# A change to a kernel

A Trainium2 kernel in raw Bass. Each change is traced through the code before it is run; then its result is given, and at the end why.

## The inputs

The reference program's inputs, by name, type and shape:

~~~text
L0_attn_hidden_states: float32 [4, 256, 512]
L0_attn_Wq: float32 [4096, 512]
L0_attn_Wk: float32 [1024, 512]
L0_attn_Wv: float32 [1024, 512]
L0_attn_Wo: float32 [512, 4096]
L0_attn_Wg: float32 [4096, 512]
L0_attn_Win: float32 [32, 512]
L0_attn_dt_bias: float32 [32]
L0_attn_A_log_bias: float32 [32]
L0_attn_gnorm_w: float32 [128]
L0_ffn_w_gate: float32 [1376, 512]
L0_ffn_w_up: float32 [1376, 512]
L0_ffn_w_down: float32 [512, 1376]
L0_c: float32 [4, 512]
L0_wmod: float32 [512, 3072]
~~~

## The kernel

This version passes the check below. Parts that the changes do not touch are left out, as marked.

~~~python
from contextlib import ExitStack
import concourse.bass as bass
from concourse import mybir
ALU = mybir.AluOpType
ACT = mybir.ActivationFunctionType
F32 = mybir.dt.float32
F32R = mybir.dt.float32r
P = 128
B, L, HID = 4, 256, 512
H, KVH, D = 32, 8, 128
CHUNK = 128
INTER = 1376
EPS = 1e-5
GRP = H // KVH
KT = HID // P
NT = B * L // P
CPB = L // CHUNK
IT = -(-INTER // P)
HALF = B * L // 2
assert CHUNK == P and D == P and CPB == 2 and HALF == 512 and GRP == 4 and NT == 8
# ... lines 21 to 33 stand in the diff
def split_lo(engine, lo, full, hi):
    return engine.tensor_tensor(lo, full, hi.bitcast(F32), ALU.subtract)
# ... lines 36 to 39 left out
def build(nc, x_in, cT_in, wmod_in, wq_in, wg_in, wkv_in, wo_in, win_in, rows_in, gnorm_in,
          wgu_in, wd_in, cst_in, out):
    modrow = nc.dram_tensor("modrow", (2, B * HID), F32, kind="Internal").ap()
    gT_dram = nc.dram_tensor("gT_dram", (H, B * L), F32, kind="Internal").ap()
    with ExitStack() as outer:
        def sb(name, shape, dt=F32):
            return outer.enter_context(nc.sbuf_tensor(name, shape, dt))
        cst = sb("cst", [P, C_TRI])
        x1 = sb("x1", [P, NT, HID])
        hT_hi = sb("hT_hi", [P, KT, B * L], F32R)
        hT_lo = sb("hT_lo", [P, KT, B * L], F32R)
# ... lines 51 to 74 stand in the diff
        self.ps = banks
        self.stats_done = sem("stats_done")
# ... lines 77 to 85 left out
    def vector_stats(self, dve, t):
        nc = self.nc
        nc.vector.bn_stats(self.stats[:, t], self.x1[:, t]).then_inc(self.stats_done, 1)
        dve.wait_ge(self.stats_done, t + 1)
        nc.vector.bn_aggr(self.mv[:, t], self.stats[:, t]).then_inc(self.mv_done, 1)
    def half(self, i):
        return slice(i * NT // 2, (i + 1) * NT // 2)
    def vector_var(self, dve, i):
        dve.wait_ge(self.mv_done, (i + 1) * NT // 2)
        self.nc.vector.tensor_scalar(self.var[:, self.half(i)], self.mv[:, self.half(i), 1], EPS, None,
                                     ALU.add).then_inc(self.var_done, 1)
    def scalar_rstd(self, act, i):
        nc, var = self.nc, self.var[:, self.half(i)]
        act.wait_ge(self.var_done, i + 1)
        nc.scalar.activation(var, var, ACT.Ln).then_inc(self.lnvar_done, 1)
        act.wait_ge(self.lnvar_done, i + 1)
        nc.scalar.activation(self.rstd[:, self.half(i)], var, ACT.Exp, scale=-0.5)\
            .then_inc(self.rstd_done, 1)
# ... lines 104 to 110 stand in the diff
        self.nc.vector.tensor_scalar(self.xn_of(t), self.x1[:, t], self.mv[:, t, 0:1],
                                     self.rstd[:, t:t + 1], ALU.subtract, ALU.mult)\
# ... lines 113 to 123 left out
    def scalar_modulate(self, act, t):
# ... lines 125 to 128 left out
        for k in range(KT):
            last = self.nc.scalar.activation(self.hf[:, t % 2, k], self.bank(t)[:, k], ACT.Identity,
                                             bias=self.shift[:, k, b:b + 1],
                                             scale=self.scale[:, k, b:b + 1])
        last.then_inc(self.hf_done, 1)
    def vector_split(self, dve, t, with_lo=True):
        hi, lo = self.hT_hi[:, :, t * P:(t + 1) * P], self.hT_lo[:, :, t * P:(t + 1) * P]
        dve.wait_ge(self.hf_done, t + 1)
        split_hi(self.nc.vector, hi, self.hf[:, t % 2]).then_inc(self.hi_done, 1)
        if with_lo:
            dve.wait_ge(self.hi_done, t + 1)
            split_lo(self.nc.vector, lo, self.hf[:, t % 2], hi).then_inc(self.lo_done, 1)
    def pool_split_lo(self, pool, t):
# ... lines 142 to 156 stand in the diff
        def ps(name):
            return ctx.enter_context(nc.psum_tensor(name, [P, HALF], F32))
        def sem(name):
            return ctx.enter_context(nc.semaphore(name))
        wq_hi, wq_lo = (sb(n, [P, GRP, KT, D], F32R) for n in ("wq_hi", "wq_lo"))
        wg_hi, wg_lo = (sb(n, [P, GRP, KT, D], F32R) for n in ("wg_hi", "wg_lo"))
# ... lines 163 to 165 left out
        raw_kv, raw_o = sb("raw_kv", [P, KT, 2 * D]), sb("raw_o", [P, GRP, HID])
        qT = sb("qT", [P, 2, GRP, HALF])
        sg = sb("sg", [P, 2, GRP, HALF])
        dec = sb("dec", [P, 2, GRP, CPB, CHUNK])
        kr = sb("kr", [P, 2, CPB, D])
# ... lines 171 to 174 left out
        vw = sb("vw", [P, GRP, D])
        state = sb("state", [P, GRP, D])
        prob = sb("prob", [P, GRP, CHUNK])
        sq, sq_hi, sq_lo = sb("sq", [P, HALF]), sb("sq_hi", [P, HALF], F32R), sb("sq_lo", [P, HALF], F32R)
        rms = sb("rms", [P, HALF])
        z = sb("z_att", [P, GRP, CHUNK])
        z_hi, z_lo = sb("z_hi", [P, GRP, CHUNK], F32R), sb("z_lo", [P, GRP, CHUNK], F32R)
        sig = sb("sig", [P, HALF])
# ... lines 183 to 187 left out
        ps_q, ps_g, ps_kv, ps_s, ps_y, ps_st, ps_ss, ps_o = (
            ps(n) for n in ("ps_q", "ps_gt", "ps_kv", "ps_s", "ps_y", "ps_st", "ps_ss", "ps_o"))
        silu_c = sb("silu_c", [P, KT * B])
        win, win_hi, win_lo = (w[:].rearrange("p (k h) -> p k h", k=KT) for w in (q_cos, sq_hi, sq_lo))
        rows = prob[:, 1, 0:2 * H].rearrange("p (r h) -> p r h", r=2)
# ... lines 193 to 199 left out
        hf = dec[:, 1].rearrange("p (s h) c i -> p s (h c) i", s=2)
        wmod = {SA: qT[:, 1], CA: sg[:, 1]}
        mod_rows = sg[0:B, 0, 0:2]
        ps_rows = {SA: ps_q[0:B], CA: ps_g[0:B]}
# ... lines 204 to 206 left out
        ps_zT = ps_gT = [ps_st, ps_ss]
        wmod[GA] = raw_o
        wmod[GB] = [raw_kv[:, 0:2].rearrange("p k d -> p (k d)"),
                    raw_kv[:, 2:4].rearrange("p k d -> p (k d)"),
                    raw_q[:].rearrange("p k d -> p (k d)"), raw_g[:].rearrange("p k d -> p (k d)")]
        wmod[SB], wmod[CB] = qT[:, 0], sg[:, 0]
# ... lines 213 to 222 stand in the diff
        sin_k = cst[:, C_SIN:C_SIN + L].rearrange("p (c d) -> p c d", c=CPB)
        wh_loaded = sem("wh_loaded")
# ... lines 225 to 239 left out
        st_ready = sem("st_ready")
        ss_ready = sem("ss_ready")
        o_ready = sem("o_ready")
# ... lines 243 to 249 left out
        sig_done = sem("sig_done")
        sg_done = sem("sg_done")
# ... lines 252 to 259 left out
        vw_done = sem("vw_done")
        qe_done = sem("qe_done")
        state_done = sem("state_done")
        prob_done = sem("prob_done")
        sq_done = sem("sq_done")
        sqhi_done = sem("sqhi_done")
        sqlo_done = sem("sqlo_done")
        zz_done = sem("zz_done")
        lnss_done = sem("lnss_done")
        rms_done = sem("rms_done")
        z_done = sem("z_done")
        zhi_done = sem("zhi_done")
        zlo_done = sem("zlo_done")
# ... lines 273 to 275 left out
        sums_done = sem("sums_done")
# ... lines 277 to 283 left out
        rows_ready = sem("rows_ready")
# ... lines 285 to 296 left out
        gT_copied = sem("gT_copied")
        gT_stored = sem("gT_stored")
# ... lines 299 to 316 stand in the diff
                if m == GB:
                    for k in range(KT):
                        sp.dma_start(wmod[m][k], wmod_in[m][:, k]).then_inc(mod_loaded[m], 16)
                else:
                    sp.dma_start(wmod[m][:], wmod_in[m]).then_inc(mod_loaded[m], 16)
            def load_head(g, j, first=False):
                if not first:
                    sp.wait_ge(wh_split, g * 4 + j)
# ... lines 325 to 356 left out
            def step(g, t, project, next_batch, next_group):
                if t % 2 == 0 and next_batch:
                    sp.wait_ge(prob_done, g * 8 + (t + 1))
# ... lines 360 to 362 left out
                if next_group and t == 1:
                    sp.wait_ge(wo_split, g + 2)
                    load_o(g + 1)
                if next_group and t == 2:
                    sp.wait_ge(kv_split, g + 1)
                    load_kv(g + 1)
                if not next_group and t == 1:
# ... lines 370 to 384 stand in the diff
            def q_block(g, t, first=False):
                half, j = (t // 4 + 1) % 2, t % 4
# ... lines 387 to 395 left out
            def g_block(g, t, k_from, k_to, first=False):
# ... lines 397 to 405 left out
            def kv_batch(g, b):
# ... lines 407 to 418 left out
            def k_turn(g, b):
                pe.wait_ge(kr_done, g * 4 + (b + 2))
                pe.wait_ge(v_done, g * 4 + (b + 2))
                for c in range(CPB):
                    last = nc.tensor.transpose(ps_kv[:, c * P:(c + 1) * P], kr[:, (b + 1) % 2, c], ident)
                last.then_inc(kt_ready, 1)
            def out_product(g, t):
# ... lines 426 to 435 left out
            def mod_row(m):
                pe.wait_ge(mod_loaded[m], 16 * KT if m == GB else 16)
                for k in range(KT):
                    last = nc.tensor.matmul(ps_rows[m], silu_c[:, k * B:(k + 1) * B], weights(m, k),
                                            start=k == 0, stop=k == KT - 1)
                last.then_inc(rows_ready, 1)
# ... lines 442 to 486 left out
            pe.wait_ge(norm.lo_done, NT // 2)
# ... lines 488 to 491 left out
            pe.wait_ge(norm.lo_done, NT)
            softplus_argument()
            q_block(0, -3)
            softplus_turn()
            g_block(0, -3, 0, KT)
            q_block(0, -2)
            g_block(0, -2, 0, KT)
            pe.wait_ge(ones_done, 1)
# ... lines 500 to 517 stand in the diff
                    for h in range(GRP):
                        nc.tensor.matmul(ps_y[:, h * P:(h + 1) * P], state[:, h], qe[:, b % 2, h],
                                         start=h == 0, stop=False)
# ... lines 521 to 552 stand in the diff
                act.wait_ge(q_ready, g * 8 + (t + 5))
                if not first:
                    act.wait_ge(rope_done, g * 8 + (t + 4))
                nc.scalar.activation(q_sin[0:64], ps_q[64:128, :], ACT.Copy)
                nc.scalar.activation(q_sin[64:128], ps_q[0:64, :], ACT.Copy).then_inc(swap_done, 1)
            def exp_gate(g, t):
                act.wait_ge(g_ready, g * 8 + (t + 5))
                nc.scalar.activation(sig[:], ps_g[:], ACT.Exp, scale=-1.0).then_inc(esig_done, 1)
            def sigmoid(g, t):
                act.wait_ge(cap_done, g * 8 + (t + 5))
                nc.scalar.activation(sig[:], sig[:], ACT.Ln, bias=1.0).then_inc(lsig_done, 1)
                act.wait_ge(lsig_done, g * 8 + (t + 5))
                nc.scalar.activation(sig[:], sig[:], ACT.Exp, scale=-1.0).then_inc(sig_done, 1)
            def exp_g(g, b):
                par = (b + 1) % 2
                act.wait_ge(dec_loaded, g * 64 + 16 * (b + 2))
                nc.scalar.activation(qe[:, par], dec[:, par, :, 1], ACT.Exp).then_inc(expg_done, 1)
            def decays(g, b):
# ... lines 571 to 579 left out
            def copy_v(g, b):
                act.wait_ge(kv_ready, g * 4 + (b + 2))
                nc.scalar.activation(v[:, (b + 1) % 2],
                                     ps_kv[:].rearrange("p (c d) -> p c d", c=CPB)[:, :, D:2 * D],
                                     ACT.Copy).then_inc(v_done, 1)
            def copy_kT(g, b):
                act.wait_ge(kt_ready, g * 4 + (b + 2))
                nc.scalar.activation(kT[:, (b + 1) % 2], ps_kv[:, 0:CPB * P], ACT.Copy)\
                    .then_inc(kT_done, 1)
# ... lines 589 to 606 left out
            for t in range(-4, 0):
# ... lines 608 to 611 left out
                if t == -2:
                    act.wait_ge(cum_ready, 1)
                    nc.scalar.activation(tok[:, :, 0], ps_z, ACT.Copy, scale=-1.0).then_inc(exp_done, 1)
                    for i in range(2):
                        act.wait_ge(gT_ready, i + 1)
                        nc.scalar.activation(gT[i], ps_gT[i][0:H], ACT.Copy).then_inc(gT_copied, 1)
                sigmoid(0, t)
                if t == -4:
                    copy_kT(0, -1)
                    for i in range(2):
                        act.wait_ge(zT_ready, i + 1)
                        nc.scalar.activation(zT[i], ps_zT[i][0:H], ACT.Copy).then_inc(zT_copied, 1)
                    act.wait_ge(chain, CHAIN_ABS)
                    nc.scalar.activation(za, za, ACT.Exp, scale=-1.0).then_inc(exp_done, 1)
                if t == -2:
                    act.wait_ge(chain, CHAIN_DIFF)
                    nc.scalar.activation(zs, zs, ACT.Exp).then_inc(exp_done, 1)
# ... lines 629 to 670 stand in the diff
                dve.wait_ge(wh_loaded, g * 128 + 32 * (j + 1))
                split_hi(nc.vector, wq_hi[:, j], raw_q[:])
                split_hi(nc.vector, wg_hi[:, j], raw_g[:]).then_inc(wh_hi_done, 1)
                dve.wait_ge(wh_hi_done, g * 4 + (j + 1))
                split_lo(nc.vector, wq_lo[:, j], raw_q[:], wq_hi[:, j])
                split_lo(nc.vector, wg_lo[:, j], raw_g[:], wg_hi[:, j]).then_inc(wh_split, 1)
            def split_kv(g):
                dve.wait_ge(kv_loaded, g * 16 + 16)
                split_hi(nc.vector, wkv_hi[:], raw_kv[:]).then_inc(kv_hi_done, 1)
                dve.wait_ge(kv_hi_done, g + 1)
                split_lo(nc.vector, wkv_lo[:], raw_kv[:], wkv_hi[:]).then_inc(kv_split, 1)
            def split_o_hi(g):
                dve.wait_ge(wo_loaded, g * 16 + 16)
                split_hi(nc.vector, wo_hi[:], raw_o[:]).then_inc(wo_hi_done, 1)
# ... lines 685 to 687 left out
            def copy_scalars(g, b, first=False):
# ... lines 689 to 694 left out
            def rotate_k(g, b):
# ... lines 696 to 705 left out
            def rotate_q_cos(g, t):
                dve.wait_ge(swap_done, g * 8 + (t + 5))
                nc.vector.tensor_tensor(q_cos[:].rearrange("p (b i) -> p b i", b=2),
                                        ps_q[:].rearrange("p (b i) -> p b i", b=2), cosT, ALU.mult)\
                    .then_inc(qcos_done, 1)
            def rotate_q_add(g, t):
                half, j = (t // 4 + 1) % 2, t % 4
                dve.wait_ge(qcos_done, g * 8 + (t + 5))
                dve.wait_ge(qsin_done, g * 8 + (t + 5))
                nc.vector.tensor_tensor(qT[:, half, j], q_cos[:], q_sin[:], ALU.add)\
                    .then_inc(rope_done, 1)
            def cap(g, t):
                dve.wait_ge(esig_done, g * 8 + (t + 5))
                nc.vector.tensor_scalar(sig[:], sig[:], EXP_CAP, None, ALU.min).then_inc(cap_done, 1)
            def gate(g, t):
                half, j = (t // 4 + 1) % 2, t % 4
                dve.wait_ge(sig_done, g * 8 + (t + 5))
                nc.vector.scalar_tensor_tensor(sg[:, half, j], ps_g[:], gnorm[:], sig[:],
                                               ALU.mult, ALU.mult).then_inc(sg_done, 1)
            def add_out(g, t):
                dve.wait_ge(o_ready, g * 8 + (t + 1))
                nc.vector.tensor_tensor(x1[:, (t - 1) % NT], x1[:, (t - 1) % NT], ps_o[:], ALU.add)\
                    .then_inc(sums_done, 1)
# ... lines 729 to 755 left out
            def decay_rates():
                nc.vector.scalar_tensor_tensor(zq, zq, 1.0, zs, ALU.add, ALU.mult).then_inc(chain, 1)
# ... lines 758 to 763 left out
                nc.vector.scalar_tensor_tensor(gdec, tok[:, :, 1], -1.0,
                                               rate.unsqueeze(1).broadcast_to([P, NT, H]),
                                               ALU.mult, ALU.mult).then_inc(chain, 1)
            def chunk_end():
                dve.wait_ge(cum_ready, 1)
                dve.wait_ge(exp_done, 2)
                nc.vector.tensor_tensor(zs, ps_glast, tok[:, :, 0], ALU.add).then_inc(chain, 1)
# ... lines 771 to 791 stand in the diff
            nc.vector.reciprocal(silu_c[:], sig_c).then_inc(siluc_done, 1)
            dve.wait_ge(siluc_done, 2)
            nc.vector.tensor_tensor(silu_c[:], silu_c[:], cT, ALU.mult).then_inc(siluc_done, 1)
            for half in range(2):
# ... lines 796 to 799 left out
                if half == 1:
                    dve.wait_ge(mod_turned, 1)
                    nc.vector.tensor_copy(modT[:, 0], ps_modT[:, 0]).then_inc(modT_done, 1)
# ... lines 803 to 818 left out
            for t in range(-4, 0):
# ... lines 820 to 835 left out
                if t == -3:
                    softplus_series(1)
                    decay_rates()
                    split_head(0, 3)
                if t == -2:
                    chunk_end()
# ... lines 842 to 849 stand in the diff
                    last = nc.vector.scalar_tensor_tensor(
# ... lines 851 to 892 stand in the diff
        @block.gpsimd
        def _(pool):
            def mask(g, b):
                cells = dec[:, (b + 1) % 2].rearrange("p h c i -> p (h c) i")
                pool.wait_ge(expg_done, g * 4 + (b + 2))
                nc.gpsimd.tensor_tensor(cells, cells,
                                        future[:].unsqueeze(1).broadcast_to([P, GRP * CPB, CHUNK]),
                                        ALU.add).then_inc(mask_done, 1)
            def rotate_q_sin(g, t):
                pool.wait_ge(swap_done, g * 8 + (t + 5))
                q2 = q_sin[:].rearrange("p (b i) -> p b i", b=2)
                nc.gpsimd.tensor_tensor(q2, q2, sinT, ALU.mult).then_inc(qsin_done, 1)
# ... lines 905 to 931 left out
            for t in range(-4, 0):
                rotate_q_sin(0, t)
                if t == -4:
                    pool.wait_ge(norm.turned, NT)
                    nc.gpsimd.memset(x1[:], 0.0).then_inc(zeros_done, 1)
# ... lines 937 to 940 left out
            def step(g, t, project, next_batch, next_group):
                b, c = t // 2, t % 2
                if project:
                    rotate_q_sin(g, t)
                if c == 1 and next_batch:
                    weigh_v(g, b)
# ... lines 947 to 954 stand in the diff
        a_hi, a_lo = sb2("a_hi", [P, IT, B * L], F32R), sb2("a_lo", [P, IT, B * L], F32R)
        EARLY = 6
        raw_d = sb2("raw_d", [P, EARLY, HID])
        grow = sb2("grow", [P, B, HID])
        d_loaded = both.enter_context(nc.semaphore("d_loaded"))
        gb_loaded = both.enter_context(nc.semaphore("gb_loaded"))
        with ExitStack() as ctx:
            def sb(name, shape, dt=F32):
# ... lines 963 to 982 stand in the diff
            up_ready = sem("up_ready")
# ... lines 984 to 987 left out
            block = ctx.enter_context(nc.Block())
            def inner_tiles(engine, step):
                step(0, 0, 0, True, True)
                with engine.Fori(0, (IT - 3) // 2) as i:
                    step(i, 2, 1, True, True)
# ... lines 993 to 1013 stand in the diff
                def step(i, per, k, prefetch, next_split):
                    if prefetch:
                        sp.wait_ge(w_split, i * per + (k + 1))
                        load_w(i, per, k + 2, k % 2)
                inner_tiles(sp, step)
            @block.tensor
            def _(pe):
# ... lines 1021 to 1030 left out
                def step(i, per, k, prefetch, next_split):
                    pe.wait_ge(w_split, i * per + (k + 1))
                    for half in range(2):
                        if k == 0:
                            pe.wait_ge(norm.lo_done, (half + 1) * NT // 2)
                        else:
                            pe.wait_ge(prod_done, i * (2 * per) + (2 * k - 1 + half))
                        product(ps_g[half], k % 2, half, 0, gate_ready)
                        product(ps_u[half], k % 2, half, 1, up_ready)
# ... lines 1040 to 1047 stand in the diff
                    for half in range(2):
                        at = i * (2 * per) + (2 * k + half + 1)
# ... lines 1050 to 1055 left out
                        nc.scalar.activation(
                            a_hi[:, bass.ds(i * per + k, 1), half * HALF:(half + 1) * HALF],
                            prod[:, half].unsqueeze(1), ACT.Copy).then_inc(ahi_done, 1)
                inner_tiles(act, step)
            @block.vector
            def _(dve):
                def split_w(i, per, k):
                    s = k % 2
                    count = 16 * (k // 2 + 1)
                    dve.wait_ge(w_loaded[s], i * (8 * per) + count)
# ... lines 1066 to 1086 stand in the diff
                    for half in range(2):
                        at = i * (2 * per) + (2 * k + half + 1)
                        dve.wait_ge(silu_done, at)
                        dve.wait_ge(up_ready, at)
                        nc.vector.tensor_tensor(prod[:, half], ps_u[half][:], prod[:, half], ALU.mult)\
# ... lines 1092 to 1098 left out
        with ExitStack() as ctx:
            def sb(name, shape, dt=F32):
                return ctx.enter_context(nc.sbuf_tensor(name, shape, dt))
            def sem(name):
                return ctx.enter_context(nc.semaphore(name))
# ... lines 1104 to 1116 left out
            block = ctx.enter_context(nc.Block())
# ... lines 1118 to 1124 left out
            def _(act):
                act.wait_ge(d_loaded, 16)
                for k in range(IT):
                    if k == EARLY:
                        act.wait_ge(d2_loaded, 16)
                    nc.scalar.activation(d_hi(k), raw_tile(k), ACT.Copy).then_inc(dhi_done, 1)
# ... lines 1131 to 1218 left out
~~~

## The check

Each version is built for the chip and then run in the instruction-level simulator with its race detector on. The run must end, and the outputs must be finite and agree with the reference within bounds. A version can fail by a data race, a semaphore race, a deadlock, NaN or inf, wrong values, a read of memory that it has not written, or a refusal by the build. The simulator fills memory that was never written with NaN and refuses most reads of bytes that still belong to an earlier tile. The race detector takes semaphore waits and drains, with what follows from them, as order. Queue order serves between TensorE's matmuls and transposes, except in the row-tile case below; on another engine it does not order a compute instruction's write after an earlier compute instruction's read, whatever the distance. It also counts as data races, when nothing orders them, two engines on one PSUM bank and 32-partition quadrant, reads included; two matmuls from different row tiles of one tiling mode into one bank and quadrant; and two Pool instructions in which different Q7 cores both read or both write the same 16 partitions, the cores being counted from each operand's start partition. A wait on an engine's compute instruction covers its earlier compute instructions. Most reads of SBUF or PSUM bytes last written under another tensor's name are refused, padding included.

## Change 1, to the kernel above

~~~diff
--- before.py
+++ after.py
@@ -21,13 +21,14 @@
 C_ID, C_COST, C_SINT, C_COS, C_SIN, C_TRI, C_END = 0, 128, 384, 640, 896, 1152, 1280
 EXP_CAP = 1e18
 MASKED = -1e30
+POOL_TILES = 6
 SERIES, INNER = (13, 11, 9, 7, 5, 3), 3
 CHAIN_ABS = 3
 CHAIN_SQUARE = CHAIN_ABS + 4
 CHAIN_G = CHAIN_SQUARE + 1 + len(SERIES) + 4
 CHAIN_DIFF = CHAIN_G + 1
 CHAIN_END = CHAIN_DIFF + 1
-GUARD_END = 8
+GUARD_END = 4
 SA, CA, GA, SB, CB, GB = range(6)
 def split_hi(engine, hi, full):
     return engine.tensor_copy(hi, full)
@@ -51,24 +52,24 @@
         tok = sb("tok", [P, NT, 3, H])
         modT = sb("modT", [P, 4, KT, B])
         gnorm = sb("gnorm", [P, 1])
+        norm_rows = [sb("stats", [P, NT, 6]), sb("mv", [P, NT, 2]), sb("var", [P, NT]),
+                     sb("rstd", [P, NT])]
         ident = cst[:, C_ID:C_ID + P]
         block_attention(nc, cst, x1, hT_hi, hT_lo, tok, modT, gnorm, ident, modrow, gT_dram,
                         x_in, cT_in, wmod_in, wq_in, wg_in, wkv_in, wo_in, win_in, rows_in,
-                        gnorm_in, cst_in)
-        block_ffn(nc, x1, hT_hi, hT_lo, modT, ident, modrow, x_in, wgu_in, wd_in, out)
+                        gnorm_in, cst_in, norm_rows)
+        block_ffn(nc, x1, hT_hi, hT_lo, modT, ident, modrow, wgu_in, wd_in, out, norm_rows)
 class Norm:
-    def __init__(self, ctx, nc, tag, x1, hT_hi, hT_lo, shift, scale, ident, banks,
-                 in_place, hf):
+    def __init__(self, ctx, nc, tag, rows, x1, hT_hi, hT_lo, shift, scale, ident, banks,
+                 in_place, hf, rows_given=False):
         def sb(name, shape, dt=F32):
             return ctx.enter_context(nc.sbuf_tensor(name + tag, shape, dt))
         def sem(name):
             return ctx.enter_context(nc.semaphore(name + tag))
         self.nc, self.x1, self.hT_hi, self.hT_lo = nc, x1, hT_hi, hT_lo
         self.shift, self.scale, self.ident = shift, scale, ident
-        self.stats = sb("stats", [P, NT, 6])
-        self.mv = sb("mv", [P, NT, 2])
-        self.var = sb("var", [P, NT])
-        self.rstd = sb("rstd", [P, NT])
+        self.stats, self.mv, self.var, self.rstd = rows
+        self.rows_given = rows_given
         self.in_place = in_place
         self.xn = x1 if in_place else sb("xn", [P, 2, HID])
         self.hf = hf
@@ -104,7 +105,7 @@
     def xn_of(self, t):
         return self.xn[:, t if self.in_place else t % 2]
     def vector_normalise(self, dve, t):
-        if t % (NT // 2) == 0:
+        if t % (NT // 2) == 0 and not self.rows_given:
             dve.wait_ge(self.rstd_done, t // (NT // 2) + 1)
         if t >= 2 and not self.in_place:
             dve.wait_ge(self.turned, t - 1)
@@ -142,15 +143,9 @@
         hi, lo = self.hT_hi[:, :, t * P:(t + 1) * P], self.hT_lo[:, :, t * P:(t + 1) * P]
         pool.wait_ge(self.hi_done, t + 1)
         split_lo(self.nc.gpsimd, lo, self.hf[:, t % 2], hi).then_inc(self.lo_done, 1)
-    def vector_all(self, dve):
-        for t in range(NT + 1):
-            if t < NT:
-                self.vector_normalise(dve, t)
-            if t >= 1:
-                self.vector_split(dve, t - 1)
 def block_attention(nc, cst, x1, hT_hi, hT_lo, tok, modT, gnorm, ident, modrow, gT_dram,
                     x_in, cT_in, wmod_in, wq_in, wg_in, wkv_in, wo_in, win_in, rows_in,
-                    gnorm_in, cst_in):
+                    gnorm_in, cst_in, norm_rows):
     with ExitStack() as ctx:
         def sb(name, shape, dt=F32):
             return ctx.enter_context(nc.sbuf_tensor(name, shape, dt))
@@ -213,10 +208,12 @@
         late_rows = dec[0:B, 0].rearrange("p h c i -> p (h c i)")\
             .rearrange("p (m n) -> p m n", m=2)
         gates, gmag = [q_cos[0:B], q_sin[0:B]], sig[0:B]
-        ps_rows.update({GA: ps_q[0:B], GB: ps_g[0:B], SB: ps_kv[0:B], CB: ps_st[0:B]})
-        ps_late_modT = ps_q[:, 0:2 * KT * B].rearrange("p (m k b) -> p m k b", m=2, k=KT)
-        norm = Norm(ctx, nc, "1", x1, hT_hi, hT_lo, modT[:, 0], modT[:, 1], ident,
+        ps_rows.update({GA: ps_q[0:B], GB: ps_g[0:B], SB: ps_kv[0:B], CB: ps_q[0:B]})
+        ps_late_modT = ps_g[:, 0:2 * KT * B].rearrange("p (m k b) -> p m k b", m=2, k=KT)
+        grow, x_again = raw_o, [qT[:, 0], sg[:, 0]]
+        norm = Norm(ctx, nc, "1", norm_rows, x1, hT_hi, hT_lo, modT[:, 0], modT[:, 1], ident,
                     [ps_s, ps_y, ps_st, ps_ss], True, hf)
+        norm2 = Norm(ctx, nc, "2", norm_rows, x1, None, None, None, None, None, None, True, None)
         cosT = cst[:, C_COST:C_COST + L].unsqueeze(1).broadcast_to([P, 2, L])
         sinT = cst[:, C_SINT:C_SINT + L].unsqueeze(1).broadcast_to([P, 2, L])
         cos_k = cst[:, C_COS:C_COS + L].rearrange("p (c d) -> p c d", c=CPB)
@@ -299,18 +296,36 @@
         gates_ready = sem("gates_ready")
         guard = sem("guard")
         rows_stored = sem("rows_stored")
+        ga_loaded = sem("ga_loaded")
+        xa_loaded = [sem(f"xa_loaded{i}") for i in range(2)]
+        scaled = [sem(f"scaled_{n}") for n in ("pool", "dve")]
+        residual = [sem(f"residual_{n}") for n in ("pool", "dve")]
         block = ctx.enter_context(nc.Block())
         def rows_of(t):
             return slice(t % 4 * P, t % 4 * P + P)
         def group_slice(g, b, size):
             g = g + 1 if b == B - 1 else g
             return bass.ds(g * size, size)
-        def groups(engine, step):
+        def groups(engine, step, tail):
             with engine.Fori(0, KVH - 1) as g:
                 for t in range(NT):
                     step(g, t, True, True, True)
             for t in range(NT):
-                step(KVH - 1, t, t < 4, t < NT - 2, False)
+                if t < 4:
+                    step(KVH - 1, t, True, True, False)
+                else:
+                    tail(KVH - 1, t)
+        def add_residual(engine, queue, who, tiles):
+            for t in tiles:
+                n = t if who == 0 else t - POOL_TILES
+                queue.wait_ge(ga_loaded, 16)
+                engine.tensor_tensor(x1[:, t], x1[:, t], grow[:, t // CPB], ALU.mult)\
+                    .then_inc(scaled[who], 1)
+                queue.wait_ge(scaled[who], n + 1)
+                queue.wait_ge(xa_loaded[t // 4], 16)
+                engine.tensor_tensor(x1[:, t], x1[:, t],
+                                     x_again[t // 4][:, t % 4], ALU.add)\
+                    .then_inc(residual[who], 1)
         @block.sync
         def _(sp):
             def load_mod(m):
@@ -370,15 +385,26 @@
                     sp.wait_ge(wo_split, KVH + 1)
                     load_mod(GA)
                     load_mod(GB)
-                if not next_group and t == 4:
+            def tail(g, t):
+                if t == 4:
+                    step(g, t, False, True, False)
                     sp.wait_ge(zz_done, g * 8 + 4)
                     load_mod(SB)
                     load_mod(CB)
-            groups(sp, step)
-            sp.wait_ge(guard, GUARD_END)
+            groups(sp, step, tail)
             for i in range(2):
+                sp.wait_ge(guard, GUARD_END * (i + 1))
                 sp.dma_start(modrow[i].rearrange("(b n) -> b n", b=B), gates[i])\
                     .then_inc(rows_stored, 16)
+                if i == 0:
+                    sp.wait_ge(rows_stored, 16)
+                    sp.dma_start(grow[:].rearrange("p b n -> p (b n)"),
+                                 modrow[0].partition_broadcast(P)).then_inc(ga_loaded, 16)
+            for i in range(2):
+                sp.wait_ge(rows_ready, 5 + i)
+                a = i * NT // 2
+                sp.dma_start(x_again[i], x_in[a:a + NT // 2].rearrange("t p n -> p t n"))\
+                    .then_inc(xa_loaded[i], 16)
             sp.wait_ge(rows_stored, 32)
         @block.tensor
         def _(pe):
@@ -500,18 +526,15 @@
             cumulative()
             q_block(0, -1)
             g_block(0, -1, 0, KT)
-            def step(g, t, project, next_batch, next_group):
+            def scores(g, t):
                 b, c, half = t // 2, t % 2, t // 4
                 pe.wait_ge(kT_done, g * 4 + (b + 1))
                 pe.wait_ge(rope_done, g * 8 + (4 * half + 4))
                 nc.tensor.matmul(ps_s[:].rearrange("p (h i) -> p h i", h=GRP),
                                  kT[:, b % 2, c * P:(c + 1) * P], qT[:, half, :, rows_of(t)],
                                  start=True, stop=True).then_inc(s_ready, 1)
-                if project:
-                    q_block(g, t)
-                out_product(g, t)
-                if c == 1 and next_batch:
-                    k_turn(g, b)
+            def y_product(g, t):
+                b, c = t // 2, t % 2
                 if c == 1:
                     pe.wait_ge(qe_done, g * 4 + (b + 1))
                     pe.wait_ge(state_done, g * 4 + (b + 1))
@@ -521,32 +544,67 @@
                 pe.wait_ge(prob_done, g * 8 + (t + 1))
                 nc.tensor.matmul(ps_y[:].rearrange("p (h i) -> p h i", h=GRP), v[:, b % 2, c], prob[:],
                                  start=c == 0, stop=True).then_inc(y_ready, 1)
-                if c == 0:
-                    pe.wait_ge(vw_done, g * 4 + (b + 1))
-                    nc.tensor.matmul(ps_st[:].rearrange("p (h e) -> p h e", h=GRP), kr[:, b % 2, 0],
-                                     vw[:], start=True, stop=True).then_inc(st_ready, 1)
-                if project:
-                    g_block(g, t, 0, KT - 1)
-                if not next_group and t == 5:
-                    mod_row(GA)
-                    mod_row(GB)
-                if not next_group and t == 6:
-                    mod_row(SB)
-                    pe.wait_ge(state_done, KVH * B)
-                    mod_row(CB)
+            def chunk_state(g, b):
+                pe.wait_ge(vw_done, g * 4 + (b + 1))
+                nc.tensor.matmul(ps_st[:].rearrange("p (h e) -> p h e", h=GRP), kr[:, b % 2, 0],
+                                 vw[:], start=True, stop=True).then_inc(st_ready, 1)
+            def square_sum(g, t):
                 pe.wait_ge(sqhi_done, g * 8 + (t + 1))
                 nc.tensor.matmul(ps_ss[:], ones[:], sq_hi[:], start=True, stop=False)
                 pe.wait_ge(sqlo_done, g * 8 + (t + 1))
                 nc.tensor.matmul(ps_ss[:], ones[:], sq_lo[:], start=False, stop=True)\
                     .then_inc(ss_ready, 1)
+            def step(g, t, project, next_batch, next_group):
+                b, c = t // 2, t % 2
+                scores(g, t)
+                if project:
+                    q_block(g, t)
+                out_product(g, t)
+                if c == 1 and next_batch:
+                    k_turn(g, b)
+                y_product(g, t)
+                if c == 0:
+                    chunk_state(g, b)
+                if project:
+                    g_block(g, t, 0, KT - 1)
+                square_sum(g, t)
                 if project:
                     g_block(g, t, KT - 1, KT)
                 if c == 0 and next_batch:
                     kv_batch(g, b)
-            groups(pe, step)
+            def tail(g, t):
+                b, c = t // 2, t % 2
+                if t == 4:
+                    scores(g, t)
+                    mod_row(GA)
+                    out_product(g, t)
+                if t == 5:
+                    k_turn(g, b)
+                if c == 1:
+                    pe.wait_ge(prob_done, g * 8 + (t + 1))
+                y_product(g, t)
+                if c == 0:
+                    chunk_state(g, b)
+                if t < NT - 1:
+                    scores(g, t + 1)
+                if t == 4:
+                    kv_batch(g, b)
+                else:
+                    pe.wait_ge(lnss_done, g * 8 + t)
+                square_sum(g, t)
+                if t > 4:
+                    out_product(g, t)
+                if t == 5:
+                    mod_row(GB)
+                if t == 6:
+                    mod_row(SB)
+                    pe.wait_ge(guard, 2)
+                    mod_row(CB)
+                if t == 7:
+                    pe.wait_ge(guard, GUARD_END + 2)
+                    mod_turn(ps_late_modT, late_rows, 4)
+            groups(pe, step, tail)
             out_product(KVH - 1, NT)
-            pe.wait_ge(guard, 2)
-            mod_turn(ps_late_modT, late_rows, 4)
         @block.scalar
         def _(act):
             def swap(g, t, first=False):
@@ -629,42 +687,62 @@
             exp_g(0, -1)
             decays(0, -1)
             act.wait_ge(ones_done, 1)
-            def step(g, t, project, next_batch, next_group):
-                b, c = t // 2, t % 2
-                if project:
-                    swap(g, t)
-                if c == 1 and next_batch:
-                    decays(g, b)
+            def squares(g, t):
                 act.wait_ge(y_ready, g * 8 + (t + 1))
                 nc.scalar.activation(sq[:], ps_y[:], ACT.Square).then_inc(sq_done, 1)
                 nc.scalar.activation(sq_hi[:], ps_y[:], ACT.Square).then_inc(sqhi_done, 1)
-                if c == 0:
-                    act.wait_ge(st_ready, g * 4 + (b + 1))
-                    nc.scalar.activation(state[:].rearrange("p h e -> p (h e)"), ps_st[:], ACT.Copy)\
-                        .then_inc(state_done, 1)
-                if c == 0 and next_batch:
-                    exp_g(g, b)
-                if c == 1 and next_batch:
-                    copy_kT(g, b)
+            def copy_state(g, b):
+                act.wait_ge(st_ready, g * 4 + (b + 1))
+                nc.scalar.activation(state[:].rearrange("p h e -> p (h e)"), ps_st[:], ACT.Copy)\
+                    .then_inc(state_done, 1)
+            def inverse_rms(g, t):
                 act.wait_ge(ss_ready, g * 8 + (t + 1))
                 nc.scalar.activation(rms[:], ps_ss[:], ACT.Ln, bias=eps_col[:], scale=1.0 / D)\
                     .then_inc(lnss_done, 1)
                 act.wait_ge(lnss_done, g * 8 + (t + 1))
                 nc.scalar.activation(rms[:], rms[:], ACT.Exp, scale=-0.5).then_inc(rms_done, 1)
-                if project:
-                    exp_gate(g, t)
+            def split_z_hi(g, t):
                 act.wait_ge(z_done, g * 8 + (t + 1))
                 nc.scalar.activation(z_hi[:], z[:], ACT.Copy).then_inc(zhi_done, 1)
-                if project:
-                    sigmoid(g, t)
-                if c == 0 and next_batch:
+            def step(g, t, project, next_batch, next_group):
+                b, c = t // 2, t % 2
+                swap(g, t)
+                if c == 1:
+                    decays(g, b)
+                squares(g, t)
+                if c == 0:
+                    copy_state(g, b)
+                    exp_g(g, b)
+                else:
+                    copy_kT(g, b)
+                inverse_rms(g, t)
+                exp_gate(g, t)
+                split_z_hi(g, t)
+                sigmoid(g, t)
+                if c == 0:
                     copy_v(g, b)
-                if not next_group and t == 6:
+            def tail(g, t):
+                b, c = t // 2, t % 2
+                if t == 5:
+                    decays(g, b)
+                    copy_kT(g, b)
+                squares(g, t)
+                if c == 0:
+                    copy_state(g, b)
+                if t == 4:
+                    copy_v(g, b)
+                    exp_g(g, b)
+                inverse_rms(g, t)
+                act.wait_ge(o_ready, g * 8 + (t + 1))
+                split_z_hi(g, t)
+                if t == 6:
                     for i, m in enumerate((SB, CB)):
                         act.wait_ge(rows_ready, 5 + i)
                         nc.scalar.activation(late_rows[:, i], ps_rows[m], ACT.Copy)\
                             .then_inc(rows_copied, 1)
-            groups(act, step)
+            groups(act, step, tail)
+            norm2.scalar_rstd(act, 0)
+            norm2.scalar_rstd(act, 1)
         @block.vector
         def _(dve):
             def split_head(g, j):
@@ -771,21 +849,18 @@
             def state_weight():
                 dve.wait_ge(exp_done, 3)
                 nc.vector.tensor_tensor(tok[:, :, 2], zs, tok[:, :, 1], ALU.mult).then_inc(chain, 1)
-            def guard_gates():
-                dve.wait_ge(rows_ready, 4)
-                ga_gb = (ps_rows[GA], ps_rows[GB])
-                for i, row in enumerate(ga_gb):
-                    nc.vector.tensor_scalar(gmag, row, -1.0, None, ALU.mult).then_inc(guard, 1)
-                    dve.wait_ge(guard, 4 * i + 1)
-                    nc.vector.tensor_tensor(gmag, gmag, row, ALU.max)
-                    nc.vector.tensor_scalar(gates[i], row, 0.0, 2.0, ALU.is_ge, ALU.mult)\
-                        .then_inc(guard, 1)
-                    dve.wait_ge(guard, 4 * i + 2)
-                    nc.vector.tensor_scalar(gates[i], gates[i], -1.0, None, ALU.add).then_inc(guard, 1)
-                    dve.wait_ge(guard, 4 * i + 3)
-                    nc.vector.scalar_tensor_tensor(gates[i], gmag, 0.25, gates[i], ALU.max, ALU.mult)\
-                        .then_inc(guard, 1)
-                    dve.wait_ge(guard, 4 * i + 4)
+            def guard_gate(i):
+                row = ps_rows[(GA, GB)[i]]
+                dve.wait_ge(rows_ready, 3 + i)
+                nc.vector.tensor_scalar(gmag, row, -1.0, None, ALU.mult).then_inc(guard, 1)
+                dve.wait_ge(guard, GUARD_END * i + 1)
+                nc.vector.tensor_tensor(gmag, gmag, row, ALU.max)
+                nc.vector.tensor_scalar(gates[i], row, 0.0, 2.0, ALU.is_ge, ALU.mult).then_inc(guard, 1)
+                dve.wait_ge(guard, GUARD_END * i + 2)
+                nc.vector.tensor_scalar(gates[i], gates[i], -1.0, None, ALU.add).then_inc(guard, 1)
+                dve.wait_ge(guard, GUARD_END * i + 3)
+                nc.vector.scalar_tensor_tensor(gates[i], gmag, 0.25, gates[i], ALU.max, ALU.mult)\
+                    .then_inc(guard, 1)
             dve.wait_ge(sigc_done, 1)
             nc.vector.tensor_scalar(sig_c, sig_c, 1.0, None, ALU.add).then_inc(siluc_done, 1)
             dve.wait_ge(siluc_done, 1)
@@ -842,8 +917,8 @@
             state_weight()
             copy_scalars(0, -1, True)
             dve.wait_ge(zeros_done, 1)
-            def step(g, t, project, next_batch, next_group):
-                b, c, half = t // 2, t % 2, t // 4
+            def probabilities(g, t):
+                b, c = t // 2, t % 2
                 dve.wait_ge(s_ready, g * 8 + (t + 1))
                 dve.wait_ge(dec_done, g * 4 + (b + 1))
                 for h in range(GRP):
@@ -851,42 +926,82 @@
                         prob[:, h], ps_s[:, h * P:(h + 1) * P], scal[:, t, 1, h:h + 1],
                         dec[:, b % 2, h, c], ALU.mult, ALU.mult)
                 last.then_inc(prob_done, 1)
-                if c == 1 and next_batch:
-                    rotate_k(g, b)
-                if project:
-                    rotate_q_cos(g, t)
-                if next_group and 1 <= t <= GRP:
-                    split_head(g + 1, t - 1)
-                if next_group and t == GRP + 1:
-                    split_kv(g + 1)
-                if project:
-                    rotate_q_add(g, t)
-                add_out(g, t)
+            def gated_y(g, t):
+                half = t // 4
                 dve.wait_ge(sqhi_done, g * 8 + (t + 1))
                 split_lo(nc.vector, sq_lo[:], sq[:], sq_hi[:]).then_inc(sqlo_done, 1)
                 dve.wait_ge(sg_done, g * 8 + (4 * half + 4))
                 nc.vector.tensor_tensor(z[:], ps_y[:].rearrange("p (h i) -> p h i", h=GRP),
                                         sg[:, half, :, rows_of(t)], ALU.mult).then_inc(zz_done, 1)
-                if c == 0 and next_batch:
-                    copy_scalars(g, b)
-                if t == 0:
-                    split_o_hi(g)
+            def normed_z(g, t):
                 dve.wait_ge(zz_done, g * 8 + (t + 1))
                 dve.wait_ge(rms_done, g * 8 + (t + 1))
                 nc.vector.tensor_tensor(z[:], z[:], rms[:].rearrange("p (h i) -> p h i", h=GRP),
                                         ALU.mult).then_inc(z_done, 1)
-                if project:
-                    cap(g, t)
+            def split_z_lo(g, t):
                 dve.wait_ge(zhi_done, g * 8 + (t + 2))
                 split_lo(nc.vector, z_lo[:], z[:], z_hi[:]).then_inc(zlo_done, 1)
+            def step(g, t, project, next_batch, next_group):
+                b, c = t // 2, t % 2
+                probabilities(g, t)
+                if c == 1:
+                    rotate_k(g, b)
+                rotate_q_cos(g, t)
+                if next_group and 1 <= t <= GRP:
+                    split_head(g + 1, t - 1)
+                if next_group and t == GRP + 1:
+                    split_kv(g + 1)
+                rotate_q_add(g, t)
+                add_out(g, t)
+                gated_y(g, t)
+                if c == 0:
+                    copy_scalars(g, b)
+                if t == 0:
+                    split_o_hi(g)
+                normed_z(g, t)
+                cap(g, t)
+                split_z_lo(g, t)
                 if t == 0:
                     split_o_lo(g)
-                if project:
-                    gate(g, t)
-                if not next_group and t == 6:
-                    guard_gates()
-            groups(dve, step)
+                gate(g, t)
+            def tail(g, t):
+                b, c = t // 2, t % 2
+                if t == 4:
+                    probabilities(g, t)
+                    add_out(g, t)
+                    guard_gate(0)
+                if t == 5:
+                    rotate_k(g, b)
+                gated_y(g, t)
+                if t == 4:
+                    copy_scalars(g, b)
+                if t < NT - 1:
+                    probabilities(g, t + 1)
+                normed_z(g, t)
+                if t > 4:
+                    add_out(g, t)
+                split_z_lo(g, t)
+                if t == 5:
+                    guard_gate(1)
+                if t == 7:
+                    for tile in range(NT // 2):
+                        stats_of(tile)
+                    norm2.vector_var(dve, 0)
+            def stats_of(tile):
+                if tile < POOL_TILES:
+                    dve.wait_ge(residual[0], tile + 1)
+                else:
+                    dve.wait_ge(residual[1], tile - POOL_TILES + 1)
+                norm2.vector_stats(dve, tile)
+            groups(dve, step, tail)
+            add_residual(nc.vector, dve, 1, range(POOL_TILES, NT - 1))
+            for tile in range(NT // 2, NT - 1):
+                stats_of(tile)
             add_out(KVH - 1, NT)
+            dve.wait_ge(sums_done, KVH * NT + 1)
+            add_residual(nc.vector, dve, 1, range(NT - 1, NT))
+            stats_of(NT - 1)
+            norm2.vector_var(dve, 1)
             dve.wait_ge(mod_turned, 2)
             nc.vector.tensor_copy(modT[:, 2], ps_late_modT[:, 0])
             nc.vector.tensor_scalar(modT[:, 3], ps_late_modT[:, 1], 1.0, None, ALU.add)
@@ -947,8 +1062,14 @@
                     weigh_q(g, b)
                 if c == 0 and next_batch:
                     mask(g, b)
-            groups(pool, step)
-def block_ffn(nc, x1, hT_hi, hT_lo, modT, ident, modrow, x_in, wgu_in, wd_in, out):
+            def tail(g, t):
+                if t < NT - 2:
+                    step(g, t, False, True, False)
+            groups(pool, step, tail)
+            for t in range(POOL_TILES):
+                pool.wait_ge(sums_done, KVH * NT - (NT - 1) + t + 1)
+                add_residual(nc.gpsimd, pool, 0, [t])
+def block_ffn(nc, x1, hT_hi, hT_lo, modT, ident, modrow, wgu_in, wd_in, out, norm_rows):
     with ExitStack() as both:
         def sb2(name, shape, dt=F32):
             return both.enter_context(nc.sbuf_tensor(name, shape, dt))
@@ -963,20 +1084,15 @@
                 return ctx.enter_context(nc.sbuf_tensor(name, shape, dt))
             def sem(name):
                 return ctx.enter_context(nc.semaphore(name))
-            xt = sb("xt", [P, 2, HID])
             raw = sb("raw_gu", [P, 2, KT, 2 * P])
             w_hi, w_lo = sb("wgu_hi", [P, 2, KT, 2 * P], F32R), sb("wgu_lo", [P, 2, KT, 2 * P], F32R)
             prod = sb("prod", [P, 2, HALF])
-            norm = Norm(ctx, nc, "2", x1, hT_hi, hT_lo, modT[:, 2], modT[:, 3], ident,
+            norm = Norm(ctx, nc, "2b", norm_rows, x1, hT_hi, hT_lo, modT[:, 2], modT[:, 3], ident,
                         [ctx.enter_context(nc.psum_tensor(f"ps_ln{i}", [P, HID], F32))
-                         for i in range(2)], False, sb("hf", [P, 2, KT, P]))
+                         for i in range(4)], False, sb("hf", [P, 2, KT, P]), True)
             ps_g = [ctx.enter_context(nc.psum_tensor(f"ps_fg{i}", [P, HALF], F32)) for i in range(2)]
             ps_u = [ctx.enter_context(nc.psum_tensor(f"ps_fu{i}", [P, HALF], F32)) for i in range(2)]
-            ga_loaded = sem("ga_loaded")
-            xt_loaded = [sem(f"xt_loaded{i}") for i in range(2)]
             w_loaded = [sem(f"wgu_loaded{i}") for i in range(2)]
-            scaled = sem("scaled")
-            residual = sem("residual")
             whi_done = sem("whi_done")
             w_split = sem("w_split")
             gate_ready = sem("gate_ready")
@@ -993,21 +1109,17 @@
                     step(i, 2, 2, True, True)
                 step(0, 0, IT - 2, False, True)
                 step(0, 0, IT - 1, False, False)
+            @block.gpsimd
+            def _(pool):
+                for t in range(NT):
+                    norm.pool_split_lo(pool, t)
             @block.sync
             def _(sp):
                 def load_w(i, per, k, parity):
                     sp.dma_start(raw[:, parity], wgu_in[bass.ds(i * per + k, 1)]
                                  .rearrange("o p k n -> (o p) k n")).then_inc(w_loaded[parity], 16)
-                sp.dma_start(grow[:].rearrange("p b n -> p (b n)"), modrow[0].partition_broadcast(P))\
-                    .then_inc(ga_loaded, 16)
-                for t in range(NT):
-                    if t >= 2:
-                        sp.wait_ge(residual, t - 1)
-                    sp.dma_start(xt[:, t % 2], x_in[t]).then_inc(xt_loaded[t % 2], 16)
-                    if t == 1:
-                        load_w(0, 0, 0, 0)
-                        load_w(0, 0, 1, 1)
-                sp.wait_ge(scaled, NT)
+                load_w(0, 0, 0, 0)
+                load_w(0, 0, 1, 1)
                 sp.dma_start(grow[:].rearrange("p b n -> p (b n)"), modrow[1].partition_broadcast(P))\
                     .then_inc(gb_loaded, 16)
                 sp.dma_start(raw_d[:], wd_in[0:EARLY].rearrange("k p n -> p k n")).then_inc(d_loaded, 16)
@@ -1040,8 +1152,6 @@
                 inner_tiles(pe, step)
             @block.scalar
             def _(act):
-                norm.scalar_rstd(act, 0)
-                norm.scalar_rstd(act, 1)
                 for t in range(NT):
                     norm.scalar_modulate(act, t)
                 def step(i, per, k, prefetch, next_split):
@@ -1066,21 +1176,14 @@
                     split_hi(nc.vector, w_hi[:, s], raw[:, s]).then_inc(whi_done, 1)
                     dve.wait_ge(whi_done, i * per + (k + 1))
                     split_lo(nc.vector, w_lo[:, s], raw[:, s], w_hi[:, s]).then_inc(w_split, 1)
-                dve.wait_ge(ga_loaded, 16)
+                norm.vector_normalise(dve, 0)
+                norm.vector_normalise(dve, 1)
                 for t in range(NT):
-                    nc.vector.tensor_tensor(x1[:, t], x1[:, t], grow[:, t // CPB], ALU.mult)\
-                        .then_inc(scaled, 1)
-                for t in range(NT):
-                    dve.wait_ge(scaled, t + 1)
-                    dve.wait_ge(xt_loaded[t % 2], 16 * (t // 2 + 1))
-                    nc.vector.tensor_tensor(x1[:, t], x1[:, t], xt[:, t % 2], ALU.add)\
-                        .then_inc(residual, 1)
-                    dve.wait_ge(residual, t + 1)
-                    norm.vector_stats(dve, t)
-                norm.vector_var(dve, 0)
-                norm.vector_var(dve, 1)
-                split_w(0, 0, 0)
-                norm.vector_all(dve)
+                    norm.vector_split(dve, t, False)
+                    if t + 2 < NT:
+                        norm.vector_normalise(dve, t + 2)
+                    if t == 2:
+                        split_w(0, 0, 0)
                 def step(i, per, k, prefetch, next_split):
                     if next_split:
                         split_w(i, per, k + 1)
~~~

### Trace

1. Hunks in order.
- Constants: `POOL_TILES = 6`, `GUARD_END` 8 to 4.
- `stats`, `mv`, `var`, `rstd` move to the outer scope as `norm_rows`; `Norm` takes them, with `rows_given`.
- `vector_all` goes.
- CB rows move from `ps_st` to `ps_q`, and `ps_late_modT` from `ps_q` to `ps_g`. `grow` is `raw_o`; `x_again` is `qT[:, 0]`, `sg[:, 0]`. `norm2` is new.
- New semaphores `ga_loaded`, `xa_loaded`, `scaled`, `residual`. `groups` gets a `tail` for t = 4..7; `add_residual` is new.
- SP: per-row guard waits, the grow load and the x loads.
- PE: `step` is cut into helpers; the tail moves `scores(t+1)` early, GA to t=4, GB to t=5, SB and CB to t=6, and the late turn to t=7.
- ACT: tail and both `scalar_rstd` calls.
- DVE: `guard_gates` becomes `guard_gate(i)`, called at t=4 and t=5; statistics and residual follow.
- Pool: residual for tiles 0..5. FFN: four norm banks, the lo split on Pool, no residual stage.

2. Residual counts, g = 7. Is x1 tile t final when Pool waits for `KVH * NT - (NT - 1) + t + 1` = 58+t? `add_out(7, t+1)` is the increment to 56+t+2 = 58+t. Tile 0 gives 58 and tile 5 gives 63. Exact.

3. DVE tile 6: `add_out(7, 7)` makes `sums_done` 64, with no direct wait before `add_residual` of tile 6. The `vector_stats` calls for tiles 0..3 come between, each with `dve.wait_ge(self.stats_done, t + 1)` on a later DVE instruction, which covers the add. Tile 7 waits for 65 explicitly. `scaled[1]` and `residual[1]` run 1, 2 for tiles 6, 7, matching `t - POOL_TILES + 1`.

4. Writers of the reused SBUF. `grow` (`raw_o`, [P,4,512]) is last read by `mod_row(GA)`. SP waits `guard` 4, which follows `rows_ready` 3, and then `rows_stored` 16 before reading `modrow[0]`. The x loads wait `rows_ready` 5 and 6, which are SB's and CB's reads of `qT[:, 0]` and `sg[:, 0]`. Both halves are [P,4,512]. The SB and CB loads wait `zz_done` 60, after the last half-0 users. Closed.

5. PE tail, t = 4, 5, 7. `scores(t+1)` overwrites `ps_s` after `y_product(t)` waited `prob_done` t+1. `probabilities(t+1)` overwrites `prob` after `s_ready` t+2, which comes behind the y matmul in PE order. For c == 1 the added `prob_done` wait protects `ps_y`, because `gated_y(t-1)` precedes `probabilities(t)` on DVE and itself waited for `sqhi_done`. For t > 4 `square_sum` waits `lnss_done` 56+t. `z_hi` waits `o_ready`. These close.

6. PSUM moves. CB into `ps_q` waits `guard` 2, behind the last read of the GA row. The turn into `ps_g` waits `guard` 6, behind the last read of the GB row. GA into `ps_q` follows `rope_done` 64, which covers the q reads and, through `swap_done`, ACT's. GB into `ps_g` at t=5 follows `prob_done` 62, past DVE's gate. Closed.

7. `guard_gate(1)` writes `gmag` after `guard_gate(0)` read it, and the old wait for count 4 is removed. `normed_z(7, 4)` waits `zz_done` 61, set by `gated_y(7, 4)`, a DVE instruction issued after `guard_gate(0)`. That closes it.

8. `guard_gate(0)` itself: is anything before it still reading what it writes? `gmag` is `sig[0:B]`. Just before on DVE, at t=3, stands `gate(7, 3)`: `scalar_tensor_tensor(sg[:, half, j], ps_g[:], gnorm[:], sig[:], ...)` with `sg_done`. It reads all of `sig`, partitions 0..3 included. `guard_gate(0)` first writes `gmag` with `tensor_scalar(gmag, row, -1.0, ...)`, which is a write after a read on the same Vector engine. Queue order does not count for that in the check, so a wait must cover `gate(7, 3)`.

9. Waits on DVE between the two:
- `s_ready` 61: `scores(7, 4)` waits `kT_done` 31 and `rope_done` 64. `rotate_q_add(7, 3)` precedes the gate, and `copy_kT` on ACT precedes `sigmoid(7, 3)`.
- `dec_done` 31: from the decays of step 3, likewise before `sigmoid`.
- `o_ready` 61: the body of `out_product` is left out. The operands it needs are the output weights `wo_hi`, `wo_lo`, split at t = 0, `z_hi`, `z_lo` of tile 3 and a free `ps_o`. `split_z_lo(7, 3)` and `add_out(7, 3)` both precede `gate(7, 3)`, so such counts do not reach it.
- `rows_ready` 3: `mod_row(GA)` waits only `mod_loaded[GA]`, whose load SP issued at t=1.

No wait in the list follows `gate(7, 3)`. The first printed wait on `sg_done` 64 is in `gated_y(7, 4)`, after `guard_gate(0)`. `prob_done` 61 would cover the gate, but PE waits on it only in `y_product(7, 4)`, after both `mod_row(GA)` and `out_product(7, 4)`. The wait for `guard` 1 comes behind the write.

10. Did the old code have this exposure? Its `guard_gates` ran at the end of t=6, long after `sg_done` 64 had been waited on, so the move to t=4 opens it. `q_cos` differs: the write to `gates[0]` comes after `guard` ≥ 1, which covers the older reads. Only the `gmag` write stands bare. The Trainium skill's Vector engine page says the pipeline drain is no visibility fence and asks for a semaphore in the same-engine read-after-write case. It does not rescue this order, and the check states the rule for a write after a read.

11. FFN: DVE normalises two tiles ahead with `xn` of two slots, guarded by `turned`. The hi split is DVE, and the lo split is Pool behind `hi_done`, on SBUF operands only, legal for Pool. Four banks plus four for gate and up make eight. `stats_of` reads land under the outer names. No further fault is visible.

12. Forecast: a data race on `sig` between `gate(7, 3)`'s read and `guard_gate(0)`'s first write, present on every schedule. The remaining doubt is the left-out body of `out_product`. The counts otherwise balance, with no deadlock seen.

Verdict before the run: it fails with a data race (chance of passing: 24 in 100).

### Result

The version failed with a data race.

~~~text
RaceCondition: Single-core race (core 0)
WRITE(sig) without proper synchronization with prior op READ(sig) which is DVE instruction #1172, but this WRITE is only synchronized with DVE instructions through #1171.
Prior Instruction I-2806 : DVE TensorScalarPtr wait:S[sig_done]>=64 out=[dt.float32@sg_set+3584:[[4096, 128], [1, 512]]] in=[dt.float32@ps_gt_set:[[512, 128], [1, 512]], dt.float32@gnorm_set:[[1, 128], [1, 1]], dt.float32@sig_set:[[512, 128], [1, 512]]] op0=AluOpType.mult reverse0=False op1=AluOpType.mult reverse1=False apply_transpose=False is_tensor_scalar_addr=False is_scalar_tensor_tensor=True is_tensor_tensor_scan=False negate_second_output=False  update:S[sg_done]++1
Current Instruction I-2816 : DVE TensorScalarPtr wait:S[rows_ready]>=3 out=[dt.float32@sig_set:[[512, 4], [1, 512]]] in=[dt.float32@ps_q_set:[[512, 4], [1, 512]], -1] op0=AluOpType.mult reverse0=False op1=AluOpType.bypass reverse1=False apply_transpose=False is_tensor_scalar_addr=False is_scalar_tensor_tensor=False is_tensor_tensor_scan=False negate_second_output=False  update:S[guard]++1
~~~

## Trying a fix

Steps 8 and 9 found it: I-2806 is `gate(7, 3)` (#1172), I-2816 `guard_gate(0)`'s first write, ordered only through #1171. `sg_done` 64 supplies the order. The same slip: `gated_y(7, 7)` overwrites `z` with no wait covering `split_z_lo(7, 6)`'s read; `sqlo_done` covers it.

~~~diff
--- before.py
+++ after.py
@@ -853,4 +853,5 @@
                 row = ps_rows[(GA, GB)[i]]
                 dve.wait_ge(rows_ready, 3 + i)
+                dve.wait_ge(sg_done, KVH * NT)
                 nc.vector.tensor_scalar(gmag, row, -1.0, None, ALU.mult).then_inc(guard, 1)
                 dve.wait_ge(guard, GUARD_END * i + 1)
@@ -932,4 +933,5 @@
                 split_lo(nc.vector, sq_lo[:], sq[:], sq_hi[:]).then_inc(sqlo_done, 1)
                 dve.wait_ge(sg_done, g * 8 + (4 * half + 4))
+                dve.wait_ge(sqlo_done, g * 8 + (t + 1))
                 nc.vector.tensor_tensor(z[:], ps_y[:].rearrange("p (h i) -> p h i", h=GRP),
                                         sg[:, half, :, rows_of(t)], ALU.mult).then_inc(zz_done, 1)
~~~

`gate(7, 3)` raises `sg_done` to 56 + 3 + 5 = 64, `KVH * NT`, before the new wait. `sqlo_done` is raised to `g * 8 + (t + 1)` by the Vector instruction just ahead, after `split_z_lo` of the previous tile; `square_sum` uses the same count. Both waits rest on earlier Vector work, so neither can deadlock. The remaining risk is a further race hidden behind left-out bodies such as `out_product` and `rotate_k`, or in the feed-forward block. Chance of passing: 77 in 100.

The patched version passed the check.

The run confirms that both waits close the Vector-side order without a deadlock; it does not test the `z` wait alone, and nothing was run on a chip. The patch cures the reported race. It moves nothing back. The `sqlo_done` wait stands in every `gated_y`, while the printed lines show the need at t = 7 only. No other printed place needs mending.

## Why change 1 failed

The rule comes from the check: on the Vector engine, queue order does not order a write after an earlier read. Before the change, `guard_gates` ran at the end of t = 6, long after the step at t = 4 had waited for the last gate's increment, so `gmag` was free by then.

On a chip, harm is unlikely. The Trainium skill's PSUM page calls the queue strict FIFO, and its Vector engine page places the pipeline drain after the last input is consumed. The stale case measured there is a read after a write. No chip was run here.

The trace in hindsight. The forecast was right. Steps 8 and 9 decided it. Step 9 leaned on the left-out `out_product` body; the reported limit of the synchronisation settles that doubt. Step 7's closure by `zz_done` 61 holds. Step 1 errs on three rows, without weight for the verdict: GB already stood at t = 5, and SB and CB at t = 6, so of the four rows only GA moves to another t.

The trace did not test `z`: step 5 does not list its reads, and the words "No further fault is visible" in step 11 are wrong for it. `add_out` now follows `gated_y` for t > 4, and at t = 7 no printed wait covers the read of `z` by `split_z_lo(7, 6)`. The left-out `out_product(7, 6)` cannot supply that order: `split_z_lo(7, 6)` waits for `split_z_hi(7, 6)`, which waits for that product's `o_ready` 63. So this is a second race by the code, but no run showed it, because the check stopped at `sig`. The patched version orders both places.

To carry over. When the order of work on an engine other than TensorE changes, take each write and find the last earlier read on that engine of any byte that it covers, under whatever view. Check that a drain, or a wait that covers that read through its own increment, a later one of its engine or what follows from these, stands before the write.
